# State-space token mixing, weight preparation, then attention and LoRA feed-forward tower

A Trainium2 kernel in raw Bass, and a series of changes to it. Each change is traced through the code, then its result is given.

token_kernel walks 16 chunks of 8 tokens: the tensor engine transposes the split x into ct1 and ct2, VectorE and GPSIMD build z from them, ScalarE and VectorE build v, and matmuls of z with v leave through kps and kout to tok_h. prepare_weights runs 56 transposition jobs through a ring of four PSUM slots; for each job `high` on ScalarE and `low` on VectorE write the two fp16 parts of a scaled weight. tower then reads tok_h batch by batch and applies normalisation, attention and the feed-forward layer as a software pipeline. Each engine has its own queue, and counted semaphores order the accesses between queues: a wait names the count that its producers' increments must have reached. A half or slot that another engine read last is in general reused after a wait that covers that reader.

## The inputs

The reference program's inputs, by name, type and shape:

~~~text
x: float32 [64, 128, 64, 2]
L0_tok_log_dt: float32 [128]
L0_tok_B: float32 [128, 64, 2]
L0_tok_inv_A_real: float32 [128, 64]
L0_tok_A_imag: float32 [128, 64]
L0_attn_wq: float32 [1024, 1024]
L0_attn_wk: float32 [256, 1024]
L0_attn_wv: float32 [256, 1024]
L0_attn_wo: float32 [1024, 1024]
L0_ffn_W_base: float32 [1024, 1024]
L0_ffn_b_base: float32 [1024]
L0_ffn_lora_A: float32 [16, 8, 1024]
L0_ffn_lora_B: float32 [16, 1024, 8]
L0_ffn_router_W: float32 [16, 1024]
L0_ffn_router_b: float32 [16]
L0_ffn_domain_prior: float32 [16]
L0_ffn_active: int32 [4]
~~~

## The kernel

This version passes the check below. Parts that the changes do not touch are left out, as marked.

~~~python
import math
from contextlib import ExitStack
import concourse.bass as bass
import numpy as np
from concourse import mybir
P = 128
ALU = mybir.AluOpType
ACT = mybir.ActivationFunctionType
AX_X = mybir.AxisListType.X
F32 = mybir.dt.float32
F16 = mybir.dt.float16
I32 = mybir.dt.int32
CB, T, NS, D = 64, 128, 64, 1024
L0 = 256
L1 = D // L0
CH = 8
NCH = T // CH
HQ, HKV, HD = 32, 8, 32
GR = HQ // HKV
KC = D // P
NQKV = (HQ + 2 * HKV) * HD
NQ, NO = NQKV // P, D // P
NE, NA, R = 16, 4, 8
AR = NA * R + NA
ROUND = 12582912.0
TURN = 6.2831850
XS = 512.0
LSHIFT = 2.0 ** -20
EPS = 1e-5
NEG = -3e38
SCALING = 2.0
C_ID, C_Q, C_L0, C_MASK, C_COS, C_SIN, C_E, C_LAST = 0, 128, 129, 385, 513, 545, 577, 578 + 0
C_DR = 578
C_OWN = C_DR + R
C_ALL = C_OWN + 1
def constants():
    c = np.zeros((P, C_ALL), np.float32)
    c[:, C_ID:C_ID + P] = np.eye(P)
    c[0:NS, C_Q] = 0.25
    c[:, C_L0:C_L0 + L0] = np.arange(L0)[None, :]
    c[:, C_MASK:C_MASK + T] = np.where(np.arange(T)[None, :] <= np.arange(T)[:, None], 0.0, NEG)
    inv = (1.0 / np.float32(10000.0) ** (np.arange(0, HD, 2, dtype=np.float32) / HD)).astype(np.float32)
    ang = (np.arange(T, dtype=np.float32)[:, None] * inv[None, :]).astype(np.float32)
    cos, sin = np.cos(ang.astype(np.float64)), np.sin(ang.astype(np.float64))
    c[:, C_COS:C_COS + HD] = np.concatenate([cos, cos], 1).astype(np.float32) * LSHIFT
    c[:, C_SIN:C_SIN + HD] = np.concatenate([-sin, sin], 1).astype(np.float32) * LSHIFT
    c[0:NE, C_E] = np.arange(NE)
    c[:, C_DR:C_DR + R] = (np.arange(P)[:, None] % R) == np.arange(R)[None, :]
    c[:, C_OWN] = np.arange(P) // R
    return c
def token_kernel(nc, sem, x, log_dt, b_re_im, inv_a, a_imag, const, ident, w, tok_h):
    with ExitStack() as ctx:
        def sb(name, shape, dt=F32):
            return ctx.enter_context(nc.sbuf_tensor(name, shape, dt))
        def pb(name, shape, dt=F32):
            return ctx.enter_context(nc.psum_tensor(name, shape, dt))
        ldt = sb("ldt", [P, 1])
        iar = sb("iar", [P, NS])
        aim = sb("aim", [P, NS])
        bri = sb("bri", [P, NS, 2])
        dt = sb("dt", [P, 1])
        ear = sb("ear", [P, NS])
        re = sb("re", [P, NS])
        turns = sb("turns", [P, 8, NS])
        whole = sb("whole", [P, 8, NS])
        sines = whole
        e0 = sb("e0", [P, NS])
        th = sb("th", [P, NS])
        wmag = sb("wmag", [P, L1 - 1, NS])
        wre = sb("wre", [P, L1 - 1, NS])
        wim = sb("wim", [P, L1 - 1, NS])
        tmp = sb("tmp", [P, 18, NS])
        gre = sb("gre", [P, L1, NS])
        gim = sb("gim", [P, L1, NS])
        mix = sb("mix", [P, 6, L1 - 1, NS])
        NT = 2 * L1 + 2
        tab_h = sb("tab_h", [P, NT, P])
        tab = sb("tab", [P, NT, P])
        tabc = sb("tabc", [P, 2, NT, CH])
        xc = sb("xc", [P, 2, CH // 2, NS, 2])
        xr = sb("xr", [P, 2, CH // 2, 2, NS])
        xs = sb("xs", [P, 2, CH // 2, 2, NS])
        u = sb("u", [P, 2, CH, L0])
        k = sb("k", [P, CH, L0])
        v = sb("v", [P, 2, CH, L0])
        z = sb("z", [P, 2, CH, L1, CB])
        c2 = sb("c2", [P, CH, CB])
        z2 = sb("z2", [P, CH, L1, CB])
        part_max = sb("part_max", [P, 2, NCH])
        kout = sb("kout", [P, 2, 4, 2, L0])
        ct1 = pb("ct1", [P, 2, CH, CB])
        ct2 = pb("ct2", [P, 2, CH, CB])
        kps = [pb(f"kps{i}", [P, 2, L0]) for i in range(4)]
        tps = [ct1, ct2]
        s_tabin = sem("tables_loaded")
        s_xin = [sem(f"x_loaded{i}") for i in range(2)]
        s_kst = [sem(f"k_stored{i}") for i in range(2)]
        s_at = sem("act_table_step")
        s_dt = sem("dve_table_step")
        s_whole = sem("table_whole_turns")
        s_tabh = sem("tables_ready")
        s_tt = sem("tables_turned")
        s_tev = sem("tables_copied")
        s_tabc = sem("chunk_tables")
        s_xs = sem("x_split")
        s_ct = sem("c_turned")
        s_u = sem("turns_ready")
        s_k = sem("whole_turns")
        s_f = sem("fraction_ready")
        s_e = sem("decay_ready")
        s_sin = sem("sine_ready")
        s_v = sem("v_ready")
        s_c2 = sem("second_c_copied")
        s_z1 = sem("z_first")
        s_z2 = sem("z_second")
        s_z = sem("z_ready")
        s_kp = sem("k_in_psum")
        s_part = sem("maxima_of_parts")
        s_kev = sem("k_copied")
        x_v = x.rearrange("c (j e) n r -> e c j (n r)", e=2)
        out_v = tok_h.rearrange("c h (q e l) -> e c h q l", e=2, l=L0)
        def chunks(eng, body):
            body(-1, 1)
            body(0, 0)
            body(1, 1)
            with eng.Fori(1, NCH // 2 - 2) as pair:
                body(pair * 2, 0)
                body(pair * 2 + 1, 1)
            for ch in range(NCH - 4, NCH):
                body(ch, ch % 2)
        def exists(ch):
            return not isinstance(ch, int) or 0 <= ch < NCH
        def by_step(c):
            return c.unsqueeze(2).to_broadcast([P, CH, L1, CB])
        def by_column(row, r):
            return tabc[:, r, row:row + L1].rearrange("p m h -> p h m").unsqueeze(3).to_broadcast([P, CH, L1, CB])
        block = ctx.enter_context(nc.Block())
        @block.sync
        def _(sp):
            sp.dma_start(const[:, :], ident).then_inc(s_tabin, 16)
            sp.dma_start(ldt[:, :], log_dt.rearrange("(h a) -> h a", a=1)).then_inc(s_tabin, 16)
            sp.dma_start(iar[:, :], inv_a).then_inc(s_tabin, 16)
            sp.dma_start(aim[:, :], a_imag).then_inc(s_tabin, 16)
            sp.dma_start(bri[:, :, :], b_re_im).then_inc(s_tabin, 16)
            def load_x(ch, r):
                for e in range(2):
                    sp.dma_start(xc[e * CB:(e + 1) * CB, r],
                                 x_v[e, :, bass.ds(ch * (CH // 2), CH // 2), :]).then_inc(s_xin[r], 16)
            load_x(0, 0)
            load_x(1, 1)
            at = 0
            for name in ("wq", "wk", "wv"):
                n = w[name].shape[0] // P
                sp.dma_start(w["raw_a"][:, at:at + n], w[name].rearrange("(i p) k -> p i k", p=P)).then_inc(w["qkv_in"], 16)
                at += n
            for h in range(HQ):
                at = h // 16 * 512 + h % GR * P + h // GR % 4 * HD
                sp.dma_start(w["raw_b"][:, :, at:at + HD],
                             w["wo"].rearrange("(i p) k -> p i k", p=P)[:, :, h * HD:(h + 1) * HD]).then_inc(w["wo_in"], 16)
            def body(ch, r):
                if isinstance(ch, int) and ch < 0:
                    for c in (2, 3):
                        sp.wait_ge(s_xs, c - 1)
                        load_x(c, c % 2)
                    return
                if exists(ch + 4):
                    sp.wait_ge(s_xs, ch + 3)
                    load_x(ch + 4, r)
                for g in range(CH // 4):
                    sp.wait_ge(s_kev, ch * CH + g * 4 + 4)
                    for e in range(2):
                        sp.dma_start(out_v[e, :, bass.ds(ch * CH + g * 4, 4)],
                                     kout[e * CB:(e + 1) * CB, g % 2]).then_inc(s_kst[g % 2], 16)
            chunks(sp, body)
            for done in s_kst:
                sp.wait_ge(done, T // 8 * 32)
        @block.gpsimd
        def _(pool):
            def body(ch, r):
                if not exists(ch + 1):
                    return
                nxt = 1 - r
                pool.wait_ge(s_c2, ch + 2)
                pool.wait_ge(s_tabc, ch + 2)
                if exists(ch):
                    pool.wait_ge(s_z, ch + 1)
                nc.gpsimd.tensor_tensor(z2[:, :], by_step(c2[:, :, :]), by_column(L1, nxt), ALU.mult).then_inc(s_z2, 1)
                pool.wait_ge(s_z2, ch + 2)
                pool.wait_ge(s_z1, ch + 2)
                nc.gpsimd.tensor_tensor(z[:, nxt], z[:, nxt], z2[:, :], ALU.add).then_inc(s_z, 1)
            chunks(pool, body)
            pool.wait_ge(w["s_mx"], 2)
            nc.gpsimd.partition_all_reduce(w["mxa"][:, 0:2], w["mx"][:, 0:2], P,
                                           bass.bass_isa.ReduceOp.max).then_inc(w["s_all"], 1)
        @block.scalar
        def _(act):
            n = [0]
            def step(ins):
                n[0] += 1
                ins.then_inc(s_at, 1)
# ... lines 201 to 206 left out
            for m in range(1, L1):
                step(nc.scalar.activation(wmag[:, m - 1], re[:, :], ACT.Exp, scale=float(m * L0)))
            act.wait_ge(s_dt, 11)
            step(nc.scalar.activation(sines[:, :, :], turns[:, :, :], ACT.Sin, scale=TURN))
# ... lines 211 to 224 left out
            def body(ch, r):
                def decay(nxt):
                    act.wait_ge(s_tabc, ch + 2)
                    if exists(ch - 1):
                        act.wait_ge(s_kp, ch * CH)
                    for h in range(CH):
                        ins = nc.scalar.activation(v[:, nxt, h], const[:, C_L0:C_L0 + L0], ACT.Exp,
                                                   scale=tabc[:, nxt, NT - 2, h:h + 1])
                    ins.then_inc(s_e, 1)
                def sine(nxt):
                    act.wait_ge(s_f, ch + 2)
                    nc.scalar.activation(u[:, nxt], u[:, nxt], ACT.Sin, scale=TURN).then_inc(s_sin, 1)
                def copies(h0, h1):
                    for h in range(h0, h1):
                        act.wait_ge(s_kp, ch * CH + h + 1)
                        if h % 4 == 0 and (not isinstance(ch, int) or ch >= 1):
                            act.wait_ge(s_kst[h // 4 % 2], ch * 32)
                        nc.scalar.activation(kout[:, h // 4 % 2, h % 4], kps[h % 4][:, :, :], ACT.Copy).then_inc(s_kev, 1)
                parts = (decay, sine) if r else (sine, decay)
                if exists(ch):
                    if exists(ch + 2):
                        split(ch + 2, r)
                if exists(ch + 1):
                    parts[0](1 - r)
                if exists(ch):
                    copies(0, 3)
                if exists(ch + 1):
                    parts[1](1 - r)
                if exists(ch):
                    copies(3, CH)
# ... lines 255 to 258 left out
        def _(dve):
            n = [0]
            def step(ins):
                n[0] += 1
                ins.then_inc(s_dt, 1)
                dve.wait_ge(s_dt, n[0])
            V = nc.vector
            TS, TT, STT = V.tensor_scalar, V.tensor_tensor, V.scalar_tensor_tensor
# ... lines 267 to 271 left out
            for m in range(1, L1):
                step(TS(turns[:, 2 * m], turns[:, 0], float(m * L0), None, ALU.mult))
                step(TS(turns[:, 2 * m + 1], turns[:, 0], float(m * L0), 0.25, ALU.mult, ALU.add))
            step(TS(tab_h[:, NT - 1, 0:NS], turns[:, 0], 1.0, None, ALU.mult))
            TS(whole[:, :, :], turns[:, :, :], ROUND, -ROUND, ALU.add, ALU.add).then_inc(s_whole, 1)
# ... lines 277 to 324 left out
            def body(ch, r):
                nxt = 1 - r
                if exists(ch + 1):
                    if exists(ch - 1):
                        dve.wait_ge(s_e, ch)
                        dve.wait_ge(s_z2, ch)
                    V.tensor_copy(tabc[:, nxt], tab[:, :, bass.ds((ch + 1) * CH, CH)]).then_inc(s_tabc, 1)
                    dve.wait_ge(s_tabc, ch + 2)
                    for h in range(CH):
                        ins = TS(u[:, nxt, h], const[:, C_L0:C_L0 + L0], tabc[:, nxt, NT - 1, h:h + 1],
                                 const[:, C_Q:C_Q + 1], ALU.mult, ALU.add)
                    ins.then_inc(s_u, 1)
                    dve.wait_ge(s_u, ch + 2)
# ... lines 338 to 344 left out
                if exists(ch + 1):
                    dve.wait_ge(s_ct, ch + 2)
                    if exists(ch):
                        dve.wait_ge(s_z2, ch + 1)
                    V.tensor_copy(c2[:, :, :], ct2[:, nxt]).then_inc(s_c2, 1)
                    if exists(ch - 1):
                        dve.wait_ge(s_kp, ch * CH)
# ... lines 352 to 359 left out
                                        AX_X, ALU.max, apply_absolute_value=True).then_inc(s_part, 1)
            chunks(dve, body)
            dve.wait_ge(s_part, 2 * NCH)
            for i in range(2):
                V.tensor_reduce(w["mx"][:, i:i + 1], part_max[:, i], AX_X, ALU.max).then_inc(w["s_mx"], 1)
        @block.tensor
        def _(pe):
            idt = const[:, C_ID:C_ID + P]
            pe.wait_ge(s_tabh, 1)
            for i in range(NT):
                half = NT // 2
                ps = tps[i // half][:, :, :, :].rearrange("p r a b -> p (r a b)")
                ins = nc.tensor.transpose(ps[:, i % half * P:(i % half + 1) * P], tab_h[:, i], idt)
                if i % half == half - 1:
                    ins.then_inc(s_tt, 1)
            pe.wait_ge(s_tev, 2)
            def turn_c(ch, r):
                pe.wait_ge(s_xs, ch + 1)
                if exists(ch - 2):
                    pe.wait_ge(s_z1, ch - 1)
                    pe.wait_ge(s_c2, ch - 1)
                for j in range(CH // 2):
                    for src, dst in ((xr, ct1), (xs, ct2)):
                        ins = nc.tensor.transpose(dst[:, r, 2 * j:2 * j + 2].rearrange("p a b -> p (a b)"),
                                                  src[:, r, j].rearrange("p a n -> p (a n)"), idt)
                ins.then_inc(s_ct, 1)
            def body(ch, r):
                if exists(ch):
                    pe.wait_ge(s_z, ch + 1)
                    pe.wait_ge(s_v, ch + 1)
                    for h in range(CH):
                        if h >= 4 or exists(ch - 1):
                            pe.wait_ge(s_kev, ch * CH + (h - 3))
                        for q in range(2):
                            ins = nc.tensor.matmul(kps[h % 4][:, q], z[:, r, h, 2 * q:2 * q + 2].rearrange("p a b -> p (a b)"),
                                                   v[:, r, h], start=True, stop=True)
                        ins.then_inc(s_kp, 1)
                    if exists(ch + 2):
                        turn_c(ch + 2, r)
                else:
                    turn_c(0, 0)
                    turn_c(1, 1)
            chunks(pe, body)
S_QKV, S_O, S_B, S_AR, S_LB, U_SC, U_O, U_B, U_AR, U_L, P_QKV, P_O, P_B, P_AR, P_LB, N_SCALES = range(16)
def prepare_weights(nc, sem, w, keep):
    with ExitStack() as ctx:
        def sb(name, shape, dt=F32):
            return ctx.enter_context(nc.sbuf_tensor(name, shape, dt))
        def pb(name, shape, dt=F32):
            return ctx.enter_context(nc.psum_tensor(name, shape, dt))
# ... lines 410 to 437 left out
        s_whi = sem("weights_high")
        s_wlo = sem("weights_low")
        s_ps = sem("small_product")
        s_lbt = sem("lora_b_turned")
        s_cst = sem("constants_made")
        jobs = []
        for i in range(NQ):
            for a in range(2):
                jobs.append((raw_a, i, a, "qkv"))
        for i in range(NO):
            for a in range(2):
                jobs.append((raw_b, i, a, "o"))
        for i in range(NO):
            for a in range(2):
                jobs.append((raw_a, i, a, "b"))
        TENSOR = {"qkv": 0, "o": 1, "b": 2}
        J_HOT, J_AR, J_LB, J_PICK, J_END = 8, 16, 2 * NQ, 2 * NQ + 6, 2 * NQ + 2 * NO
        block = ctx.enter_context(nc.Block())
        @block.sync
        def _(sp):
            sp.dma_start(la[:, :], w["lora_a"].rearrange("e r k -> (e r) k")).then_inc(s_small, 16)
            sp.dma_start(rw[:, :], w["router_w"]).then_inc(s_small, 16)
            sp.dma_start(acti[:, :], w["active"].rearrange("(o a) -> o a", o=1).to_broadcast([P, NA])).then_inc(s_small, 16)
            sp.dma_start(prb[:, 0:1], w["prior"].rearrange("(e o) -> e o", o=1)).then_inc(s_small, 16)
            sp.dma_start(prb[:, 1:2], w["router_b"].rearrange("(e o) -> e o", o=1)).then_inc(s_small, 16)
            sp.dma_start(keep["bias"][:, :], w["b_base"].rearrange("(o n) -> o n", o=1).to_broadcast([P, D])).then_inc(s_small, 16)
            for c in range(KC):
                sp.dma_start(lb[:, c], w["lora_b"][:, c * P:(c + 1) * P, :].rearrange("e o r -> o e r")).then_inc(s_in[3], 16)
            half = NO // 2
            for i in range(2):
                sp.wait_ge(s_wt, 2 * half * (i + 1))
                sp.dma_start(raw_a[:, i * half:(i + 1) * half],
                             w["wb"][i * half * P:(i + 1) * half * P].rearrange("(i p) k -> p i k", p=P)).then_inc(s_in[2], 16)
        @block.gpsimd
        def _(pool):
            nc.gpsimd.memset(mpow[:, :], -0.5)
            nc.gpsimd.memset(keep["shift"][:, :], LSHIFT).then_inc(s_cst, 1)
            pool.wait_ge(s_lmx, 1)
            nc.gpsimd.partition_all_reduce(mxa[:, 2:3], mx[:, 2:3], P, bass.bass_isa.ReduceOp.max).then_inc(s_all, 1)
            pool.wait_ge(s_lmx, 3)
            nc.gpsimd.partition_all_reduce(mxa[:, 3:5], mx[:, 3:5], P, bass.bass_isa.ReduceOp.max).then_inc(s_all, 1)
        @block.scalar
        def _(act):
            nc.scalar.activation(id16[:, :], const[:, C_ID:C_ID + P], ACT.Copy).then_inc(s_cst, 1)
            def high(j):
                raw, i, a, name = jobs[j]
                if i == 0 and a == 0:
                    act.wait_ge(s_scal[TENSOR[name]], 1)
                act.wait_ge(s_wt, j + 1)
                nc.scalar.activation(keep[name + "_hi"][:, 4 * a:4 * a + 4, i * P:(i + 1) * P], ring[j % 4][:, :, :],
                                     ACT.Copy, scale=scal[:, S_QKV + TENSOR[name]:S_QKV + TENSOR[name] + 1]).then_inc(s_whi, 1)
            for j in range(J_LB):
                high(j)
            act.wait_ge(s_lbt, 1)
            nc.scalar.activation(lbt[:, :], ps_b[:, :, :].rearrange("p a b -> p (a b)"), ACT.Copy).then_inc(s_lbt, 1)
            for j in range(J_LB, J_END):
                high(j)
            act.wait_ge(s_pr, 1)
            nc.scalar.activation(prs[:, :], prs[:, :], ACT.Ln).then_inc(s_pr, 1)
            act.wait_ge(s_scal[3], 1)
            act.wait_ge(s_ps, 3)
            nc.scalar.activation(keep["lbs"][:, :], ps_b[:, :, :].rearrange("p a b -> p (a b)"), ACT.Copy,
                                 scale=scal[:, S_LB:S_LB + 1]).then_inc(s_lbt, 1)
            nc.scalar.activation(keep["ar_hi"][:, :, :], ps_ar[:, :, :], ACT.Copy,
                                 scale=scal[:, S_AR:S_AR + 1]).then_inc(s_lbt, 1)
            for j in range(J_END, len(jobs)):
                high(j)
        @block.vector
        def _(dve):
            V = nc.vector
            TS, TT, STT = V.tensor_scalar, V.tensor_tensor, V.scalar_tensor_tensor
            n = [0]
            k = [0]
            def scale_step(ins):
                n[0] += 1
                ins.then_inc(s_sc, 1)
                dve.wait_ge(s_sc, n[0])
# ... lines 515 to 518 left out
            def absmax(col, src):
                V.tensor_reduce(mx[:, col:col + 1], src, mybir.AxisListType.XY, ALU.max,
                                apply_absolute_value=True).then_inc(s_lmx, 1)
# ... lines 522 to 526 left out
            def col(i):
                return scal[:, i:i + 1]
            def low(j):
                raw, i, a, name = jobs[j]
                dve.wait_ge(s_whi, j + 1)
                cut = (slice(None), slice(4 * a, 4 * a + 4), slice(i * P, (i + 1) * P))
                STT(keep[name + "_lo"][cut], ring[j % 4][:, :, :], col(S_QKV + TENSOR[name]), keep[name + "_hi"][cut],
                    ALU.mult, ALU.subtract).then_inc(s_wlo, 1)
            dve.wait_ge(s_all, 1)
            powers(0, 1)
            scale_step(TT(col(U_SC), col(P_QKV), col(P_QKV), ALU.mult))
            TS(col(U_SC), col(U_SC), -1.0 / math.sqrt(HD) / 64.0, None, ALU.mult).then_inc(s_scal[0], 1)
            for j in range(J_HOT):
                low(j)
            dve.wait_ge(s_small, 96)
            hot_step(V.tensor_copy(actf[:, :], acti[:, :]))
            hot_step(TS(hot[:, :], actf[0:NE, :], const[0:NE, C_E:C_E + 1], None, ALU.is_equal))
            hot_step(TS(own[:, :], actf[:, :], const[:, C_OWN:C_OWN + 1], None, ALU.is_equal))
            for i in range(4):
                hot_step(TT(sel[:, i], own[:, :].unsqueeze(2).to_broadcast([P, NA, R]),
                            const[:, C_DR:C_DR + R].unsqueeze(1).to_broadcast([P, NA, R]), ALU.mult))
            for i in range(2):
                ins = TS(prw[:, i], const[0:NE, C_L0:C_L0 + P], 0.0, prb[:, i:i + 1], ALU.mult, ALU.add)
            ins.then_inc(s_sel, 1)
            for j in range(J_HOT, 2 * NQ):
                low(j)
            powers(1, 2)
            STT(col(U_O), col(P_QKV), 2.0 ** -17, col(P_O), ALU.mult, ALU.mult).then_inc(s_scal[1], 1)
            dve.wait_ge(s_ps, 1)
            TS(prs[:, :], ps_p[:, 0], 1e-12, None, ALU.add).then_inc(s_pr, 1)
            dve.wait_ge(s_in[2], 32)
            absmax(2, raw_a[:, 0:NO, :])
            for j in range(2 * NQ, J_PICK):
                low(j)
            dve.wait_ge(s_ps, 3)
            absmax(3, ps_ar[:, :, :])
            absmax(4, ps_b[:, :, :])
            for j in range(J_PICK, J_END):
                low(j)
            dve.wait_ge(s_all, 3)
            powers(2, 3)
            TS(col(U_B), col(P_B), 2.0 ** -14 / XS, None, ALU.mult).then_inc(s_scal[2], 1)
            powers(3, 5)
            scale_step(TS(col(U_AR), col(P_AR), 2.0 ** -14 / XS, None, ALU.mult))
            STT(col(U_L), col(P_AR), SCALING * 2.0 ** -17, col(P_LB), ALU.mult, ALU.mult).then_inc(s_scal[3], 1)
            dve.wait_ge(s_pr, 2)
            TT(keep["lp"][:, :], prs[:, :], ps_p[:, 1], ALU.add)
            dve.wait_ge(s_lbt, 4)
            for i in (1, 3):
                rows = slice(32 * i, 32 * i + 32)
                STT(keep["lbs"][rows, :], ps_b[rows].rearrange("p a b -> p (a b)"), scal[rows, S_LB:S_LB + 1],
                    keep["lbs"][rows, :], ALU.mult, ALU.subtract)
            STT(keep["ar_lo"][:, :, :], ps_ar[:, :, :], col(S_AR), keep["ar_hi"][:, :, :], ALU.mult, ALU.subtract)
            for j in range(J_END, len(jobs)):
                low(j)
        @block.tensor
        def _(pe):
            idt = const[:, C_ID:C_ID + P]
            def turn(j):
                raw, i, a, name = jobs[j]
                if i == 0 and a == 0:
                    pe.wait_ge(s_in[TENSOR[name]], {"qkv": 48, "o": 16 * HQ, "b": 32}[name])
                if j >= 4:
                    pe.wait_ge(s_wlo, j - 3)
                for c in range(4):
                    ins = nc.tensor.transpose(ring[j % 4][:, c], raw[:, i, (4 * a + c) * P:(4 * a + c + 1) * P], idt)
                ins.then_inc(s_wt, 1)
            for j in range(J_AR):
                turn(j)
            pe.wait_ge(s_sel, 1)
            for i in range(2):
                ins = nc.tensor.matmul(ps_p[:, i], prw[:, i], hot[:, :], start=True, stop=True)
            ins.then_inc(s_ps, 1)
            for c in range(KC):
                nc.tensor.matmul(ps_ar[:, c, 0:NA * R], la[:, c * P:(c + 1) * P],
                                 sel[:, 0].rearrange("p a r -> p (a r)"), start=True, stop=True)
                ins = nc.tensor.matmul(ps_ar[:, c, NA * R:AR], rw[:, c * P:(c + 1) * P], hot[:, :], start=True, stop=True)
            ins.then_inc(s_ps, 1)
            for j in range(J_AR, J_LB):
                turn(j)
            pe.wait_ge(s_in[3], 16 * KC)
            for c in range(KC):
                ins = nc.tensor.transpose(ps_b[:, c // 4, c % 4 * P:(c % 4 + 1) * P], lb[:, c].rearrange("p e r -> p (e r)"), idt)
            ins.then_inc(s_lbt, 1)
            for j in range(J_LB, J_PICK):
                turn(j)
            pe.wait_ge(s_lbt, 2)
            for i in range(2):
                ins = nc.tensor.matmul(ps_b[:, i], sel[:, :, :, :].rearrange("p i a r -> p (i a r)"),
                                       lbt[:, i * 512:(i + 1) * 512], start=True, stop=True)
            ins.then_inc(s_ps, 1)
            for j in range(J_PICK, len(jobs)):
                turn(j)
def tower(nc, sem, tok_h, keep, out):
    with ExitStack() as ctx:
        def sb(name, shape, dt=F32):
            return ctx.enter_context(nc.sbuf_tensor(name, shape, dt))
        def pb(name, shape, dt=F32):
            return ctx.enter_context(nc.psum_tensor(name, shape, dt))
        const, id16, scal, mpow, shift = (keep[k] for k in ("const", "id16", "scal", "mpow", "shift"))
# ... lines 627 to 722 left out
        MADE = {"k": 1, 0: 2, 1: 3, 2: 4, 3: 5}
        TURNED = {0: 1, 1: 2, "k": 3, 2: 4, 3: 5}
        def turns(eng, turn):
            for b in range(-2, 3):
                turn(b, b >= 0, b >= -1, True, b >= 1, b >= 2)
            with eng.Fori(3, CB - 2) as b:
                turn(b, True, True, True, True, True)
            for b in range(CB - 2, CB + 2):
                turn(b, b < CB, b < CB - 1, False, b <= CB, True)
        def some(n):
            return not isinstance(n, int) or n > 0
        def await_(eng, s, n):
            if some(n):
                eng.wait_ge(s, n)
        block = ctx.enter_context(nc.Block())
        @block.sync
        def _(sp):
            def turn(b, attention, qkv, norm, rest, finish):
                if norm:
                    await_(sp, s_xn, b + 2)
                    sp.dma_start(hin[:, :], tok_h[bass.ds(b + 2, 1)].rearrange("o t k -> (o t) k")).then_inc(s_hin, 16)
                if finish:
                    sp.wait_ge(s_lev, (b - 1) * 2)
                    sp.dma_start(out[bass.ds(b - 2, 1)].rearrange("o t k -> (o t) k"), r[:, :]).then_inc(s_out, 16)
                if attention:
                    await_(sp, s_wev, b * 2)
                    sp.dma_start(hres[:, :], tok_h[bass.ds(b, 1)].rearrange("o t k -> (o t) k")).then_inc(s_hres, 16)
            turns(sp, turn)
            sp.wait_ge(s_out, CB * 16)
        @block.gpsimd
        def _(pool):
            def turn(b, attention, qkv, norm, rest, finish):
                def normalise(u):
                    pool.wait_ge(s_rec, b * 8 + (u + 1))
                    pool.wait_ge(s_exp, b * 8 + (u + 1))
                    p = probs[:, u % 2]
                    nc.gpsimd.tensor_tensor(p, p, rsum[:, u % 2].unsqueeze(2).to_broadcast([P, GR, T]),
                                            ALU.mult).then_inc(s_norm, 1)
                def rope(j):
                    n, a, hs = b + 1, j % 2, 8 if j == 0 else 16
                    pool.wait_ge(s_rope, n * 3 + (j + 1))
                    nc.gpsimd.tensor_tensor(rope_a[:, a, 0:hs], rope_a[:, a, 0:hs], rope_b[:, a, 0:hs],
                                            ALU.add).then_inc(s_rope2, 1)
                if attention:
                    normalise(0)
                if norm:
                    pool.wait_ge(s_bn1, (b + 2) * 4 + 4)
                    nc.gpsimd.tensor_tensor(rstd1[:, :], var1[:, :], mpow[:, :], ALU.pow).then_inc(s_rstd1, 1)
                if attention:
                    pool.wait_ge(s_vev, b + 1)
                    await_(pool, s_pv, b * 2)
                    nc.gpsimd.tensor_tensor(v_cur[:, :], v_next[:, :], shift[:, :].to_broadcast([P, HKV * HD]),
                                            ALU.mult).then_inc(s_v, 1)
                    normalise(1)
                    normalise(2)
                if qkv:
                    rope(0)
                if attention:
                    normalise(3)
                if rest:
                    pool.wait_ge(s_bn2, b * 4)
                    nc.gpsimd.tensor_tensor(rstd2[:, :], var2[:, :], mpow[:, :], ALU.pow).then_inc(s_rstd2, 1)
                if attention:
                    normalise(4)
                if qkv:
                    rope(1)
                if attention:
                    normalise(5)
                if qkv:
                    rope(2)
                if attention:
                    normalise(6)
                if rest:
                    pool.wait_ge(s_yn, b)
                    nc.gpsimd.tensor_tensor(r[:, :], r[:, :], keep["bias"][:, :], ALU.add).then_inc(s_bias, 1)
                if attention:
                    normalise(7)
            turns(pool, turn)
        @block.scalar
        def _(act):
            A = nc.scalar.activation
            def turn(b, attention, qkv, norm, rest, finish):
                n, m, p = b + 1, b + 2, b - 1
                def exps(u):
# ... lines 807 to 835 left out
                def copy_stack(of, c):
# ... lines 837 to 840 left out
                    A(stack[:, at], bank_a[0 if c == 2 else 1][:, :].bitcast(F16).rearrange("p (h t) -> p h t", t=T),
                      ACT.Copy).then_inc(s_sev, 1)
                def high(dst, bank, i, ready, count, free, used, done):
                    act.wait_ge(ready, count + (i + 1))
                    await_(act, free, used)
                    A(dst[:, 4 * i:4 * i + 4], bank[:, :].rearrange("p (c t) -> p c t", c=4), ACT.Copy).then_inc(done, 1)
                def x_high(i):
                    high(xt_hi, bank_a[0], i, s_xt, m * 2, s_q, m * 2, s_xhi)
                def y_high(i):
                    high(yt_hi, bank_b[i], i, s_yt, p * 2, s_ff, p * 2, s_yhi)
# ... lines 851 to 908 left out
                if rest:
                    act.wait_ge(s_zt, b)
                    await_(act, s_lo, p * 2)
                    A(zt[:, :], pv[:, 0, 0:P // 2].bitcast(F16), ACT.Copy).then_inc(s_zev, 1)
            turns(act, turn)
        @block.vector
        def _(dve):
            V = nc.vector
            TS, TT, STT = V.tensor_scalar, V.tensor_tensor, V.scalar_tensor_tensor
            def col(i):
                return scal[:, i:i + 1]
            def turn(b, attention, qkv, norm, rest, finish):
                n, m, p, f = b + 1, b + 2, b - 1, b - 2
                def maxima(u):
# ... lines 923 to 926 left out
                    for g in range(GR):
                        ins = V.tensor_tensor_reduce(masked[:, u % 2, g], score[u % 2][:, g], const[:, C_MASK:C_MASK + T],
                                                     col(U_SC), 3e38, ALU.add, ALU.min, negmax[:, u % 2, g:g + 1])
                    ins.then_inc(s_max, 1)
# ... lines 931 to 939 left out
                def rope(j):
# ... lines 941 to 947 left out
                    if j == 2 or some(n):
                        done = n * 5 + (1 if j == 2 else 0)
                        dve.wait_ge(s_hhi, done)
                        dve.wait_ge(s_heads, done)
                    src = src.rearrange("p (h d) -> p h d", d=HD)
                    half = HD // 2
                    cos = const[:, C_COS:C_COS + HD].unsqueeze(1).to_broadcast([P, hs, HD])
                    TT(rope_a[:, a, 0:hs], src, cos, ALU.mult)
                    for lo, hi in ((0, half), (half, 0)):
                        sin = const[:, C_SIN + lo:C_SIN + lo + half].unsqueeze(1).to_broadcast([P, hs, half])
                        ins = TT(rope_b[:, a, 0:hs, lo:lo + half], src[:, :, hi:hi + half], sin, ALU.mult)
                    ins.then_inc(s_rope, 1)
# ... lines 960 to 969 left out
                def norm_stats(src, stats, mv, var, mark, s_bn, c, last):
# ... lines 971 to 978 left out
                    TS(var[:, :], mv[:, 1:2], EPS, 1.0 / (XS * XS), ALU.add, ALU.mult).then_inc(s_bn, 1)
                def low(dst, hi, bank, i, s_hi, count, done):
                    dve.wait_ge(s_hi, count + (i + 1))
                    TT(dst[:, 4 * i:4 * i + 4], bank[:, :].rearrange("p (c t) -> p c t", c=4), hi[:, 4 * i:4 * i + 4],
                       ALU.subtract).then_inc(done, 1)
                def add_wo(i):
                    dve.wait_ge(s_w, p * 2 + (i + 1))
# ... lines 986 to 990 left out
                    dve.wait_ge(s_wev, p * 2 + (i + 1))
                def add_out(i, bank, scale, ready, before, count, done):
                    dve.wait_ge(ready, f * 2 + (i + 1))
                    dve.wait_ge(before, count)
                    cut = slice(i * 512, (i + 1) * 512)
                    STT(r[:, cut], bank[:, :], col(scale), r[:, cut], ALU.mult, ALU.add).then_inc(done, 1)
                if finish:
                    add_out(0, bank_b[1], U_B, s_ff, s_bias, f + 1, s_fev)
# ... lines 999 to 1052 left out
                if rest:
                    low(yt_lo, yt_hi, bank_b[0], 0, s_yhi, p * 2, s_ylo)
                    low(yt_lo, yt_hi, bank_b[1], 1, s_yhi, p * 2, s_ylo)
                if qkv:
                    heads_low(1)
# ... lines 1058 to 1082 left out
                if norm:
                    low(xt_lo, xt_hi, bank_a[0], 0, s_xhi, m * 2, s_xlo)
                if attention:
                    maxima(7)
# ... lines 1087 to 1091 left out
                if norm:
                    low(xt_lo, xt_hi, bank_a[0], 1, s_xhi, m * 2, s_xlo)
            turns(dve, turn)
        @block.tensor
        def _(pe):
            MM = nc.tensor.matmul
            idt = const[:, C_ID:C_ID + P]
            def turn(b, attention, qkv, norm, rest, finish):
                n, m, p, f = b + 1, b + 2, b - 1, b - 2
                def scores(u):
# ... lines 1102 to 1116 left out
                def attend(c, a):
# ... lines 1118 to 1128 left out
                    ins.then_inc(s_pv, 1)
                def dense(bank, lhs, name, cols, part, done):
                    hi, lo = keep[name + "_hi"], keep[name + "_lo"]
                    for c in range(4 * part, 4 * part + 4):
                        for i, (x, w) in enumerate(((lhs[0], hi), (lhs[0], lo), (lhs[1], hi))):
                            ins = MM(bank, x(c), w[:, c, cols], start=(c == 0 and i == 0), stop=(c == KC - 1 and i == 2))
                    if part == 1:
                        ins.then_inc(done, 1)
                def by_chunk(t):
                    return lambda c: t[:, c]
# ... lines 1139 to 1162 left out
                def turn_heads(of, c, free):
# ... lines 1164 to 1169 left out
                    ins.then_inc(s_st, 1)
                def turn_norm(src, bank, i, done):
                    for c in range(4):
                        ins = nc.tensor.transpose(bank[:, c * T:(c + 1) * T], src[:, (4 * i + c) * P:(4 * i + c + 1) * P], idt)
                    ins.then_inc(done, 1)
                def ffn(j, part):
                    dense(bank_b[1 - j][:, :], yt, "b", slice(j * 512, (j + 1) * 512), part, s_ff)
# ... lines 1177 to 1275 left out
                if rest:
                    pe.wait_ge(s_zs, b)
                    used = b * 2 + 1 if attention else b * 2
                    pe.wait_ge(s_ahi, used)
                    pe.wait_ge(s_alo, used)
                    nc.tensor.transpose(pv[:, 0, 0:P // 2].bitcast(F16), zs[:, :, :, :].rearrange("p a b c -> p (a b c)"),
                                        id16[:, :]).then_inc(s_zt, 1)
            turns(pe, turn)
def vit_tower_kernel(nc, x, log_dt, b_re_im, inv_a, a_imag, wq, wk, wv, wo, wb, b_base, lora_a, lora_b,
                     router_w, router_b, prior, active, const_in, out):
    tok_h = nc.dram_tensor("tok_h", [CB, T, D], F32).ap()
    with ExitStack() as ctx:
        def sem(name):
            return ctx.enter_context(nc.semaphore(name))
        def sb(name, shape, dt=F32):
            return ctx.enter_context(nc.sbuf_tensor(name, shape, dt))
        const = sb("const", [P, C_ALL])
        raw_scope = ctx.enter_context(ExitStack())
        raw_a = raw_scope.enter_context(nc.sbuf_tensor("raw_a", [P, NQ, D], F32, side="right"))
        raw_b = raw_scope.enter_context(nc.sbuf_tensor("raw_b", [P, NO, D], F32, side="right"))
        weights = {"wq": wq, "wk": wk, "wv": wv, "wo": wo, "wb": wb, "b_base": b_base, "lora_a": lora_a,
                   "lora_b": lora_b, "router_w": router_w, "router_b": router_b, "prior": prior, "active": active,
                   "raw_a": raw_a, "raw_b": raw_b, "qkv_in": sem("qkv_loaded"), "wo_in": sem("wo_loaded"),
                   "mx": sb("mx", [P, 5]), "mxa": sb("mxa", [P, 5]), "s_mx": sem("maxima_by_partition"),
                   "s_all": sem("maxima")}
        token_kernel(nc, sem, x, log_dt, b_re_im, inv_a, a_imag, const, const_in, weights, tok_h)
        keep = {"const": const, "id16": sb("id16", [P, P], F16), "scal": sb("scal", [P, N_SCALES]),
                "mpow": sb("mpow", [P, 1]), "shift": sb("shift", [P, 1]), "bias": sb("bias", [P, D]), "lp": sb("lp", [P, NA]),
                "lbs": sb("lbs", [P, D], F16)}
        for name, cols in (("qkv", NQKV), ("o", D), ("b", D), ("ar", AR)):
            for part in ("hi", "lo"):
                keep[f"{name}_{part}"] = sb(f"{name}_{part}", [P, KC, cols], F16)
        prepare_weights(nc, sem, weights, keep)
        raw_scope.close()
        tower(nc, sem, tok_h, keep, out)
_INS = ['x', 'L0_tok_log_dt', 'L0_tok_B', 'L0_tok_inv_A_real', 'L0_tok_A_imag', 'L0_attn_wq', 'L0_attn_wk', 'L0_attn_wv',
        'L0_attn_wo', 'L0_ffn_W_base', 'L0_ffn_b_base', 'L0_ffn_lora_A', 'L0_ffn_lora_B', 'L0_ffn_router_W',
        'L0_ffn_router_b', 'L0_ffn_domain_prior', 'L0_ffn_active']
def kernel(**inputs):
    import numpy as _np
    import concourse.bacc as _bacc
    from concourse import mybir as _mybir
    from concourse.bass_utils import run_bass_kernel_spmd as _run
    nc = _bacc.Bacc("TRN2", target_bir_lowering=False, num_devices=1)
    arrays, args = {}, []
    for name in _INS:
        a = _np.ascontiguousarray(inputs[name])
        arrays[f"in_{name}_dram"] = a
        args.append(nc.dram_tensor(f"in_{name}_dram", a.shape, _mybir.dt.from_np(a.dtype), kind="ExternalInput").ap())
    arrays["constants_dram"] = constants()
    args.append(nc.dram_tensor("constants_dram", (P, C_ALL), F32, kind="ExternalInput").ap())
    args.append(nc.dram_tensor("out_0_dram", (CB, T, D), F32, kind="ExternalOutput").ap())
# ... lines 1328 to 1331 left out
~~~

## The check

Each version is built for the chip and then run in the instruction-level simulator with its race detector on. The run must end, and the outputs must be finite and agree with the reference within bounds. A version can fail by a data race (a PSUM bank conflict among them), a semaphore race, a deadlock, NaN or inf, wrong values, a read of memory that it has not written, or a refusal by the build. The simulator fills memory that was never written with NaN and refuses most reads of bytes that still belong to an earlier tile.

## Change 1, to the kernel above

~~~diff
--- before.py
+++ after.py
@@ -377,7 +377,7 @@
                 pe.wait_ge(s_xs, ch + 1)
                 if exists(ch - 2):
                     pe.wait_ge(s_z1, ch - 1)
-                    pe.wait_ge(s_c2, ch - 1)
+                    pe.wait_ge(s_z2, ch - 1)
                 for j in range(CH // 2):
                     for src, dst in ((xr, ct1), (xs, ct2)):
                         ins = nc.tensor.transpose(dst[:, r, 2 * j:2 * j + 2].rearrange("p a b -> p (a b)"),
~~~

In turn_c, the tensor engine's third wait before it rewrites its half of ct1 and ct2 now names s_z2 in place of s_c2, with the same count. Two things are to be checked: whether s_z2 at ch - 1 implies that the copy of ct2[:, r] into c2 for chunk ch - 2 has finished, and whether s_z2 can reach that count without needing the transposes that wait for it.

The printed reader of ct2 is `V.tensor_copy(c2[:, :, :], ct2[:, nxt]).then_inc(s_c2, 1)`. body(-1) makes the copy for chunk 0, so the copy for chunk ch - 2 raises s_c2 to ch - 1. GPSIMD forms that chunk's z2 in its body(ch - 3), where `pool.wait_ge(s_c2, ch + 2)` asks for ch - 1, and that product's `.then_inc(s_z2, 1)` brings s_z2 to ch - 1. One product per chunk raises s_z2, so s_z2 at ch - 1 implies that ct2[:, r] has been read. ct1 keeps `pe.wait_ge(s_z1, ch - 1)`.

In the tensor engine's body(ch), turn_c(ch + 2, r) stands behind `pe.wait_ge(s_z, ch + 1)` and asks for s_z2 at ch + 1. GPSIMD raises s_z to ch + 1 with the add of its body(ch - 1), which stands behind `pool.wait_ge(s_z2, ch + 2)`, there ch + 1. The count is thus already reached when the new wait is met. It rests on the transposes of chunk ch, issued in an earlier turn, and turn_c(0) and turn_c(1) skip both waits. No circle forms.

Verdict: it passes the check.

Result: the version passed the check.

## Change 2, to the kernel above

~~~diff
--- before.py
+++ after.py
@@ -29,14 +29,15 @@
 EPS = 1e-5
 NEG = -3e38
 SCALING = 2.0
-C_ID, C_Q, C_L0, C_MASK, C_COS, C_SIN, C_E, C_LAST = 0, 128, 129, 385, 513, 545, 577, 578 + 0
-C_DR = 578
+C_ID, C_Q, C_L0, C_MASK, C_COS, C_SIN, C_E = 0, 128, 129, 385, 513, 545, 577
+C_DR = C_E + 1
 C_OWN = C_DR + R
-C_ALL = C_OWN + 1
+C_ONE = C_OWN + 1
+C_ALL = C_ONE + 1
 def constants():
     c = np.zeros((P, C_ALL), np.float32)
     c[:, C_ID:C_ID + P] = np.eye(P)
-    c[0:NS, C_Q] = 0.25
+    c[0::2, C_Q] = 0.25
     c[:, C_L0:C_L0 + L0] = np.arange(L0)[None, :]
     c[:, C_MASK:C_MASK + T] = np.where(np.arange(T)[None, :] <= np.arange(T)[:, None], 0.0, NEG)
     inv = (1.0 / np.float32(10000.0) ** (np.arange(0, HD, 2, dtype=np.float32) / HD)).astype(np.float32)
@@ -47,6 +48,7 @@
     c[0:NE, C_E] = np.arange(NE)
     c[:, C_DR:C_DR + R] = (np.arange(P)[:, None] % R) == np.arange(R)[None, :]
     c[:, C_OWN] = np.arange(P) // R
+    c[:, C_ONE] = 1
     return c
 def token_kernel(nc, sem, x, log_dt, b_re_im, inv_a, a_imag, const, ident, w, tok_h):
     with ExitStack() as ctx:
~~~

The constants table sets C_Q to 0.25 on even partitions rather than the first NS, drops C_LAST, and gains a column of ones, C_ONE, that widens C_ALL by one. Two things are to be checked: whether the partitions holding 0.25 in C_Q are those where u needs a quarter turn, given the row order of tab and z, and whether every other column of const keeps its contents and fits.

turn_c transposes `src[:, r, j].rearrange("p a n -> p (a n)")`, with component a outside the 64 states n. In ct1, ct2 and z, state n therefore sits at partitions n and 64 + n. In tab, `TS(tab_h[:, NT - 1, 0:NS], turns[:, 0], 1.0, None, ALU.mult)` likewise puts the turns of states 0 to 63 on partitions 0 to 63 after the transpose. u is l times these turns plus C_Q, and ACT.Sin with scale=TURN follows, so 0.25 selects a cosine.

`c[0:NS, C_Q] = 0.25` gave one component cosines and the other sines, as the real part of a complex product takes them. `c[0::2, C_Q] = 0.25` turns 32 cosines of the lower half into sines and 32 sines of the upper half into cosines. Since n and 64 + n have equal parity, both components of a state now get the same function; at l = 0 an odd state has a sine of 0 twice.

The other columns hold: C_DR stays 578, C_OWN 586, C_ONE is 587, and const and constants_dram are both C_ALL = 588 wide. The mixed tokens in tok_h are wrong.

Verdict: it gives wrong values.

Result: the version gave wrong values.

~~~text
output 0 (64, 128, 1024): relative error 1.028e+00 (under 2e-2 is asked for); farthest at (33, 11, 1011): -1.3039287328720093 for 2.447568655014038
~~~

## Change 3, to the kernel above

This one passes the check and is taken as given; later changes start from it.

~~~diff
--- before.py
+++ after.py
@@ -87,14 +87,14 @@
         c2 = sb("c2", [P, CH, CB])
         z2 = sb("z2", [P, CH, L1, CB])
         part_max = sb("part_max", [P, 2, NCH])
-        kout = sb("kout", [P, 2, 4, 2, L0])
+        kout = ctx.enter_context(nc.sbuf_tensor("kout", [P, 2, 4, 2, L0], F32, side="right"))
         ct1 = pb("ct1", [P, 2, CH, CB])
         ct2 = pb("ct2", [P, 2, CH, CB])
         kps = [pb(f"kps{i}", [P, 2, L0]) for i in range(4)]
         tps = [ct1, ct2]
         s_tabin = sem("tables_loaded")
         s_xin = [sem(f"x_loaded{i}") for i in range(2)]
-        s_kst = [sem(f"k_stored{i}") for i in range(2)]
+        s_kst = w["k_stored"]
         s_at = sem("act_table_step")
         s_dt = sem("dve_table_step")
         s_whole = sem("table_whole_turns")
@@ -172,8 +172,6 @@
                         sp.dma_start(out_v[e, :, bass.ds(ch * CH + g * 4, 4)],
                                      kout[e * CB:(e + 1) * CB, g % 2]).then_inc(s_kst[g % 2], 16)
             chunks(sp, body)
-            for done in s_kst:
-                sp.wait_ge(done, T // 8 * 32)
         @block.gpsimd
         def _(pool):
             def body(ch, r):
@@ -455,6 +453,8 @@
         block = ctx.enter_context(nc.Block())
         @block.sync
         def _(sp):
+            for done in w["k_stored"]:
+                sp.wait_ge(done, T // 8 * 32)
             sp.dma_start(la[:, :], w["lora_a"].rearrange("e r k -> (e r) k")).then_inc(s_small, 16)
             sp.dma_start(rw[:, :], w["router_w"]).then_inc(s_small, 16)
             sp.dma_start(acti[:, :], w["active"].rearrange("(o a) -> o a", o=1).to_broadcast([P, NA])).then_inc(s_small, 16)
@@ -598,12 +598,11 @@
                 ins = nc.tensor.matmul(ps_p[:, i], prw[:, i], hot[:, :], start=True, stop=True)
             ins.then_inc(s_ps, 1)
             for c in range(KC):
+                turn(J_AR + c)
                 nc.tensor.matmul(ps_ar[:, c, 0:NA * R], la[:, c * P:(c + 1) * P],
                                  sel[:, 0].rearrange("p a r -> p (a r)"), start=True, stop=True)
                 ins = nc.tensor.matmul(ps_ar[:, c, NA * R:AR], rw[:, c * P:(c + 1) * P], hot[:, :], start=True, stop=True)
             ins.then_inc(s_ps, 1)
-            for j in range(J_AR, J_LB):
-                turn(j)
             pe.wait_ge(s_in[3], 16 * KC)
             for c in range(KC):
                 ins = nc.tensor.transpose(ps_b[:, c // 4, c % 4 * P:(c % 4 + 1) * P], lb[:, c].rearrange("p e r -> p (e r)"), idt)
@@ -1296,6 +1295,7 @@
         weights = {"wq": wq, "wk": wk, "wv": wv, "wo": wo, "wb": wb, "b_base": b_base, "lora_a": lora_a,
                    "lora_b": lora_b, "router_w": router_w, "router_b": router_b, "prior": prior, "active": active,
                    "raw_a": raw_a, "raw_b": raw_b, "qkv_in": sem("qkv_loaded"), "wo_in": sem("wo_loaded"),
+                   "k_stored": [sem(f"k_stored{i}") for i in range(2)],
                    "mx": sb("mx", [P, 5]), "mxa": sb("mxa", [P, 5]), "s_mx": sem("maxima_by_partition"),
                    "s_all": sem("maxima")}
         token_kernel(nc, sem, x, log_dt, b_re_im, inv_a, a_imag, const, const_in, weights, tok_h)
~~~

## Change 4, on top of change 3

~~~diff
--- before.py
+++ after.py
@@ -554,9 +554,11 @@
             STT(col(U_O), col(P_QKV), 2.0 ** -17, col(P_O), ALU.mult, ALU.mult).then_inc(s_scal[1], 1)
             dve.wait_ge(s_ps, 1)
             TS(prs[:, :], ps_p[:, 0], 1e-12, None, ALU.add).then_inc(s_pr, 1)
+            for j in range(2 * NQ, J_LB + 2):
+                low(j)
             dve.wait_ge(s_in[2], 32)
             absmax(2, raw_a[:, 0:NO, :])
-            for j in range(2 * NQ, J_PICK):
+            for j in range(J_LB + 2, J_PICK):
                 low(j)
             dve.wait_ge(s_ps, 3)
             absmax(3, ps_ar[:, :, :])
~~~

On the vector engine, the first two low calls of the "o" jobs move ahead of the wait on s_in[2] and absmax(2, ...), and the later loop starts at J_LB + 2. Two things are to be checked: whether s_whi can reach those two jobs' counts without anything that absmax(2, ...) releases, and whether the two loops run each job from 2 * NQ to J_PICK once, in the order s_wlo counts.

low(24) and low(25) wait for s_whi at 25 and 26. ScalarE reaches high(24) after high(0) to high(23) and `act.wait_ge(s_lbt, 1)`, which the tensor engine meets after transposing lb. high(24) also needs s_scal[1], raised by the U_O line that VectorE issues before the moved loop, and s_wt at 25. For that, turn(24) needs the wo loads and s_wlo at 21, and turn(25) needs 22; VectorE has already issued low(8) to low(23), which bring s_wlo to 24. The lb loads stand in the sync queue before its waits on s_wt. absmax(2, ...) raises s_lmx, whose reduction leads to the scales of the "b" jobs, first used by high(40). Jobs 24 and 25 need none of it.

2 * NQ and J_LB are both 24, and J_PICK is 30. The first loop runs 24 and 25, the second 26 to 29, so each job runs once and ascending. s_wlo still equals j + 1 after low(j), as `pe.wait_ge(s_wlo, j - 3)` assumes, and turn(28), which asks for 25, is released no later.

Verdict: it passes the check.

Result: the version passed the check.
